# A change to a kernel

A Trainium2 kernel in raw Bass. Each change is traced through the code before it is run; then its result is given, and at the end why.

## The inputs

From the reference program:

~~~python
kernel_name = 'mk_flamingo_gated_d4_seqx_r8_027d01'
~~~

The reference program's inputs, by name, type and shape:

~~~text
x: float32 [32, 128, 128]
ctx_1024: float32 [32, 77, 128]
g_xattn: float32 [4]
g_ffn: float32 [4]
L0_xattn_Wq: float32 [128, 128]
L0_xattn_bq: float32 [128]
L0_xattn_Wk: float32 [128, 128]
L0_xattn_bk: float32 [128]
L0_xattn_Wv: float32 [128, 128]
L0_xattn_bv: float32 [128]
L0_xattn_Wo: float32 [128, 128]
L0_xattn_bo: float32 [128]
L0_ffn_router_w: float32 [8, 128]
L0_ffn_w1: float32 [8, 128, 512]
L0_ffn_w2: float32 [8, 512, 128]
L1_xattn_sim_alpha: float32 [1]
L1_xattn_sim_beta: float32 [1]
L1_ffn_router_w: float32 [8, 128]
L1_ffn_router_b: float32 [8]
L1_ffn_w1: float32 [8, 128, 512]
L1_ffn_b1: float32 [8, 512]
L1_ffn_w2: float32 [8, 512, 128]
L1_ffn_b2: float32 [8, 128]
L1_ffn_gamma: float32 [128]
L1_ffn_beta: float32 [128]
L2_xattn_Wq: float32 [128, 128]
L2_xattn_Wk: float32 [128, 128]
L2_xattn_Wv: float32 [128, 128]
L2_xattn_Wo: float32 [128, 128]
L2_ffn_m1: float32 [128, 64]
L2_ffn_m2: float32 [64, 8, 64]
L2_ffn_mb: float32 [8, 64]
L2_ffn_w1: float32 [128, 8, 64]
L2_ffn_w2: float32 [64, 8, 128]
L2_ffn_b2: float32 [128]
L3_xattn_gamma_media: float32 [128]
L3_xattn_beta_media: float32 [128]
L3_xattn_gamma_lat: float32 [128]
L3_xattn_beta_lat: float32 [128]
L3_xattn_Wq: float32 [128, 1024]
L3_xattn_bq: float32 [1024]
L3_xattn_Wkv: float32 [128, 2048]
L3_xattn_bkv: float32 [2048]
L3_xattn_Wo: float32 [1024, 128]
L3_xattn_bo: float32 [128]
L3_ffn_Wg: float32 [128, 8]
L3_ffn_Ws1: float32 [128, 256]
L3_ffn_Ws3: float32 [128, 256]
L3_ffn_Ws2: float32 [256, 128]
L3_ffn_We1: float32 [8, 128, 256]
L3_ffn_We3: float32 [8, 128, 256]
L3_ffn_We2: float32 [8, 256, 128]
~~~

## The kernel

This version passes the check below. Parts that the changes do not touch are left out, as marked.

~~~python
from contextlib import ExitStack
import concourse.bass as bass
from concourse import mybir
ALU = mybir.AluOpType
ACT = mybir.ActivationFunctionType
AX = mybir.AxisListType
F32 = mybir.dt.float32
BF16 = mybir.dt.bfloat16
F32R = mybir.dt.float32r
B = 32
S = 128
D = 128
KC = 77
HEADS = 16
DK = D // HEADS
HG = 4
NG = HEADS // HG
GB = 4
NGB = B // GB
GT = GB * S
E0, F0 = 8, 512
MX, MY, ML = 8, 64, 64
E3, F3 = 8, 256
H3 = 8
KV = KC + S
EPS = 1e-5
VPAD = D // HG + DK
DEPTH = 6
HALVES = 2
HBATCH = B // HALVES
TILE = 256
TILES = HBATCH * S * 2 // TILE + E0 - 1
SLOTS = TILES * TILE
PGROUPS = HBATCH // GB
SLOT_ROWS = 23
def wait(eng, sem, value):
    if isinstance(value, int) and value <= 0:
        return
    eng.wait_ge(sem, value)
def pipeline(eng, step, n=B, looped=None):
    looped = n - 2 if looped is None else looped
# ... lines 42 to 44 left out
    with eng.Fori(0, (looped - 2) // 2) as i:
        step(i * 2 + 2, 0, True, True, True)
        step(i * 2 + 3, 1, True, True, True)
    for i in range(looped, n - 2):
        step(i, i % 2, True, True, True)
# ... lines 50 to 62 stand in the diff
def row_of(ap):
    return ap.partition_broadcast(128)
def column_of(ap):
    return ap.rearrange("(p a) -> p a", a=1)
def allocate(nc, ctx):
    def sb(name, shape, dtype=F32):
        return ctx.enter_context(nc.sbuf_tensor(name, shape, dtype))
    m = Memory()
    m.x = sb("x_residual", [S, B, D])
    m.ctx = sb("context_rows", [KC, B, D])
    m.ctx_t = sb("context_transposed", [D, B * KC])
    m.moments = sb("x_moments", [S, B, 6])
    m.mean2 = sb("x_mean_doubled", [S, B])
    m.halves = sb("x_halves_difference", [S, B])
    m.var = sb("x_variance", [S, B])
# ... lines 78 to 83 stand in the diff
    m.one = sb("one", [128, 1])
    m.ident = sb("identity", [128, 128])
    m.ident_bf = sb("identity_bf16", [128, 128], BF16)
    m.group_mask = sb("head_in_group_mask", [128, HG])
    m.gate = sb("tanh_gates", [128, 8])
    m.down = sb("descending_count", [128, 128])
    m.earlier = sb("earlier_rows", [128, 128], BF16)
    m.all_ones = sb("all_ones", [128, 128], BF16)
# ... lines 92 to 94 left out
    m.scattered = {n: [ctx.enter_context(nc.semaphore(f"scattered_{h}_ffn{n}")) for h in range(HALVES)] for n in (0, 3)}
    m.gathered = {n: [ctx.enter_context(nc.semaphore(f"gathered_{k}_ffn{n}")) for k in range(4)] for n in (0, 3)}
    m.zeros = sb("zeros", [128, SLOT_ROWS, D])
    m.sorted_x = [nc.dram_tensor(f"sorted_x_{h}", (SLOTS, D), F32, kind="Internal").ap() for h in range(HALVES)]
    m.sorted_y = [nc.dram_tensor(f"sorted_y_{h}", (SLOTS, D), F32, kind="Internal").ap() for h in range(HALVES)]
    m.psum = ctx.enter_context(nc.psum_tensor("psum", [128, 8, 512], F32))
    m.wq0, m.wk0, m.wv0, m.wo0 = (sb(f"L0_w{c}", [D, D]) for c in "qkvo")
    m.wq2, m.wk2, m.wv2, m.wo2 = (sb(f"L2_w{c}_transposed", [D, D]) for c in "qkvo")
# ... lines 103 to 106 left out
    m.router_t = sb("L0_router_transposed", [D, E0])
# ... lines 108 to 139 left out
def prepare(nc, ctx, m, a):
    def sem(name):
        return ctx.enter_context(nc.semaphore(name))
# ... lines 143 to 148 left out
    m.scratch_cleared = sem("scratch_cleared")
# ... lines 150 to 154 left out
    with nc.Block() as block:
# ... lines 156 to 220 left out
        def _(pe):
# ... lines 222 to 233 left out
            nc.tensor.transpose(m.psum[:, 1, 0:E0], m.router_raw[:, :], m.ident[0:E0, 0:E0]).then_inc(tr_done, 1)
        @block.vector
        def _(dve):
            dve.wait_ge(ident_ready, 1)
            nc.vector.tensor_copy(m.ident_bf[:, :], m.ident[:, :]).then_inc(identb_ready, 1)
            nc.vector.tensor_reduce(m.group_mask[:, :], m.ident[:, :].rearrange("p (j h d) -> p h j d", h=HG, d=DK),
                                    AX.XY, ALU.add).then_inc(mask_ready, 1)
# ... lines 241 to 244 left out
            for b in range(B):
                dve.wait_ge(x_loaded[b * LOADS_X // B], 16)
                nc.vector.bn_stats(m.moments[:, b, :], m.x[:, b, :])
            dve.wait_ge(tanh_done, 1)
            nc.vector.tensor_scalar(m.row_bo0[:, :], m.row_bo0[:, :], m.gate[:, 0:1], None, ALU.mult).then_inc(gated, 1)
# ... lines 250 to 258 stand in the diff
    dve.wait_ge(parts_ready, before * 4 + 3)
# ... lines 260 to 282 stand in the diff
        xn = sb("xn", [S, 2, D])
        xt = sb("xt", [D, 2, S])
        qt = sb("qt", [D, 2, S])
        ktm = sb("kt_masked", [D, 2, HG, KC])
        vpad = sb("v_padded", [KC, 2, HEADS, VPAD])
        e = sb("exp_scores", [S, 2, HEADS, KC])
        negmax = sb("negated_max", [S, 2, n_rec], BF16)
        total = sb("softmax_sum", [S, 2, n_rec])
# ... lines 291 to 302 left out
        with nc.Block() as block:
            @block.gpsimd
            def _(pool):
                clear(pool)
                nc.gpsimd.memset(vpad[:, :, :, :], 0.0).then_inc(s["zeroed"], 1)
                def step(b, par, front, middle, back, tail):
                    if ahead(b, front):
                        wait(pool, s["v_in_psum"], b + 1)
                        nc.gpsimd.tensor_copy(cts[:, par, :], m.ctx_t[:, bass.ds((b + 2) * KC, KC)]).then_inc(s["ct_ready"], 1)
                    if front and layer == 0:
# ... lines 313 to 318 stand in the diff
                            heads = slice(g * HG, (g + 1) * HG)
                            rec = recip[:, par, :].unsqueeze(1) if over_heads else recip[:, par, heads].unsqueeze(2)
# ... lines 321 to 327 stand in the diff
                nc.scalar.activation(m.sd[:, :], m.var[:, :], ACT.Sqrt, bias=m.eps[:, 0:1]).then_inc(s["sd_ready"], 1)
                preload(nc, m, ACT.Exp)
                def copy_group(b, g):
                    wait(act, s["pt_in_psum"], (b - 1) * NG + g + 1)
                    wait(act, s["ot_in_psum"], b - 1)
                    nc.scalar.copy(pt[:, g * HG:(g + 1) * HG, :],
# ... lines 334 to 339 stand in the diff
                        if layer == 0:
                            nc.scalar.activation(ot[:, :], m.psum[:, 7, 0:S], ACT.Identity,
                                                 bias=m.bias_columns[:, 2:3]).then_inc(s["ot_ready"], 1)
                        else:
                            nc.scalar.copy(ot[:, :], m.psum[:, 7, 0:S]).then_inc(s["ot_ready"], 1)
                    if front:
                        wait(act, s["xt_in_psum"], b + 2)
                        wait(act, s["proj_in_psum"], b)
                        nc.scalar.copy(xt[:, nxt, :], m.psum[:, 6, 0:S]).then_inc(s["xt_ready"], 1)
# ... lines 349 to 351 left out
                    if middle:
                        wait(act, s["shifted"], b + 1)
                        wait(act, s["pt_in_psum"], (b - 1) * NG)
                        nc.scalar.activation(e[:, par, :, :].rearrange("p (j h) k -> p j (h k)", h=HG),
                                             m.psum[:, 0:NG, 0:HG * KC], ACT.Exp, scale=DK ** -0.5).then_inc(s["exp_ready"], 1)
                    if front:
                        wait(act, s["proj_in_psum"], b + 2)
                        wait(act, s["scores_done"], b)
                        if layer == 0:
                            nc.scalar.activation(qt[:, nxt, :], m.psum[:, 6, S:2 * S], ACT.Identity,
                                                 bias=m.bias_columns[:, 0:1]).then_inc(s["q_ready"], 1)
                        else:
                            nc.scalar.copy(qt[:, nxt, :], m.psum[:, 6, S:2 * S]).then_inc(s["q_ready"], 1)
                    if middle:
                        if isinstance(b, int) and b == 0:
                            act.wait_ge(s["zeroed"], 1)
                        wait(act, s["v_in_psum"], b + 1)
                        wait(act, s["ot_in_psum"], b - 1)
                        nc.scalar.copy(vpad[:, par, :, 0:DK], m.psum[0:KC, 6, 3 * S:4 * S].rearrange("p (h d) -> p h d", d=DK))\
# ... lines 371 to 384 stand in the diff
                        nc.vector.tensor_reduce(per_row(negmax, par), scores_view(), AX.XY if over_heads else AX.X,
                                                ALU.max, negate=True).then_inc(s["negmax_ready"], 1)
                    if tail:
                        wait(dve, s["y_done"], b - 1)
                        if layer == 0:
# ... lines 390 to 395 stand in the diff
                        nc.vector.tensor_copy(pt[:, 2 * HG:3 * HG, :], m.psum[0:KC, 4, :].rearrange("p (h s) -> p h s", s=S)).then_inc(pt_read[2], 1)
                    if front:
                        wait(dve, s["q_ready"], b + 2)
                        wait(dve, s["v_ready"], b + 1)
                        kin = m.psum[:, 6, 2 * S:2 * S + KC].unsqueeze(1).to_broadcast([D, HG, KC])
                        mask = m.group_mask[:, :].unsqueeze(2).to_broadcast([D, HG, KC])
                        nc.vector.scalar_tensor_tensor(ktm[:, nxt, :, :], kin, m.bias_columns[:, 1:2] if layer == 0 else 0.0,
                                                       mask, ALU.add, ALU.mult).then_inc(s["k_ready"], 1)
                    if ahead(b, front):
# ... lines 405 to 410 stand in the diff
                            wait(dve, s["sum_ready"], b)
                            nc.vector.tensor_tensor(partial[:, 0:8, :], e[:, par, 0:8, :], e[:, par, 8:16, :], ALU.add).then_inc(s["half_sums"], 1)
# ... lines 413 to 417 left out
                            nc.vector.tensor_tensor(total[:, par, :], partial[:, 12, :], partial[:, 13, :], ALU.add).then_inc(s["sum_ready"], 1)
                        else:
                            nc.vector.tensor_reduce(total[:, par, :], e[:, par, :, :], AX.X, ALU.add).then_inc(s["sum_ready"], 1)
                        wait(dve, s["sum_ready"], b + 1)
                        wait(dve, s["probs_ready"], (b - 1) * NG)
# ... lines 423 to 431 stand in the diff
                    if g >= 2:
# ... lines 433 to 438 stand in the diff
                    last.then_inc(s["pt_in_psum"], 1)
                def projections(b, par, nxt, front, middle):
# ... lines 441 to 448 left out
                    if front:
                        nc.tensor.matmul(m.psum[:, 6, S:2 * S], wq[:, :], xt[:, nxt, :], start=True, stop=True)
                        wait(pe, s["ct_ready"], b + 2)
                        nc.tensor.matmul(m.psum[:, 6, 2 * S:2 * S + KC], wk[:, :], cts[:, nxt, :], start=True, stop=True)\
# ... lines 453 to 458 stand in the diff
                        wait(pe, s["exp_ready"], b)
                        for j in range(NG):
                            rows = slice(32 * j, 32 * j + 32)
                            last = nc.tensor.matmul(m.psum[:, j, 0:HG * KC], qt[rows, par, :],
                                                    ktm[rows, par, :, :].rearrange("p h k -> p (h k)"), start=True, stop=True)
                        last.then_inc(s["scores_done"], 1)
                    if front:
# ... lines 466 to 468 left out
                        wait(pe, s["v_ready"], b)
# ... lines 470 to 475 stand in the diff
                    if back:
                        transposes(b, nxt, 0)
                        transposes(b, nxt, 1)
                    if middle:
                        wait(pe, s["negmax_ready"], b + 1)
                        for j in range(NG):
                            nm = negmax[:, par, :]
                            nm = nm.unsqueeze(1) if over_heads else nm[:, j * HG:(j + 1) * HG].unsqueeze(2)
                            last = nc.tensor.matmul(m.psum[:, j, 0:HG * KC].rearrange("p (h k) -> p h k", k=KC), m.ident_bf[:, :],
                                                    nm.to_broadcast([S, HG, KC]), start=False, stop=True, skip_group_check=True)
# ... lines 486 to 488 left out
                    if back:
                        transposes(b, nxt, 2)
                        transposes(b, nxt, 3)
# ... lines 492 to 508 stand in the diff
            return ctx.enter_context(nc.sbuf_tensor(f"{name}_ffn{layer}", shape, dtype))
        self.layer = layer
        self.xn = sb("xn", [S, B, D])
        self.xts = sb("xt", [D, B * S if layer == 3 else 2 * GT])
        self.probs = sb("probs", [S, HALVES, HBATCH, E0])
        self.work, self.rec = sb("work", [S, HBATCH]), sb("weight_recip", [S, HBATCH])
        self.top = sb("top_probs", [S, 2, HBATCH])
        self.pick = sb("pick", [S, 2, HBATCH, E0])
        self.either = sb("picked_either", [S, HALVES, HBATCH * E0], BF16)
        self.total = sb("batch_totals", [S, E0, HBATCH])
        self.before = sb("before_in_batch", [S, E0, HBATCH])
        self.upto = sb("running_totals", [S, E0, HBATCH])
        self.count_i = sb("expert_tiles_int", [S, E0], mybir.dt.int32)
        self.count = sb("expert_tiles", [S, E0])
        self.first = sb("expert_first_tile", [S, E0])
        self.last = sb("expert_tiles_upto", [S, E0])
        self.rank = sb("slot_by_expert", [S, E0, HBATCH])
        self.product = sb("slot_products", [S, HBATCH, E0])
        self.slot_f = sb("slot_float", [S, 2, HBATCH])
        self.slot = sb("slot", [S, HALVES, 2, HBATCH], mybir.dt.uint32)
        self.weight = sb("expert_weight", [S, HALVES, 2, HBATCH])
        self.work_row = sb("tile_experts_passed", [1, TILES])
        self.passed = sb("tile_passed", [1, TILES, E0])
        self.expert = sb("tile_expert", [1, HALVES, TILES], mybir.dt.int32)
def pick_experts(nc, m, r, half, link, picked):
    p, wide = r.probs[:, half, :, :], [S, HBATCH, E0]
    def spread(t):
        return t.unsqueeze(2).to_broadcast(wide)
    down = m.down[:, 0:E0].unsqueeze(1).to_broadcast(wide)
    if r.layer == 0:
        link(nc.vector.tensor_reduce(r.work[:, :], p, AX.X, ALU.add))
        link(nc.vector.reciprocal(r.rec[:, :], r.work[:, :]))
        link(nc.vector.tensor_tensor(p, p, spread(r.rec[:, :]), ALU.mult))
    else:
        link(nc.vector.tensor_scalar(p, p, 1.0, None, ALU.add))
        link(nc.vector.reciprocal(p, p))
    for k in range(2):
        pk = r.pick[:, k, :, :]
        link(nc.vector.tensor_reduce(r.top[:, k, :], p, AX.X, ALU.max))
        link(nc.vector.tensor_tensor(pk, p, spread(r.top[:, k, :]), ALU.is_ge))
        link(nc.vector.tensor_tensor(pk, pk, down, ALU.mult))
        link(nc.vector.tensor_reduce(r.work[:, :], pk, AX.X, ALU.max))
        link(nc.vector.tensor_tensor(pk, pk, spread(r.work[:, :]), ALU.is_equal))
        if k == 0:
            link(nc.vector.scalar_tensor_tensor(p, pk, -4.0, p, ALU.mult, ALU.add))
    nc.vector.tensor_tensor(r.either[:, half, :].rearrange("p (b e) -> p b e", e=E0), r.pick[:, 0, :, :], r.pick[:, 1, :, :], ALU.add).then_inc(picked, 1)
def weigh_experts(nc, m, r, half, link):
    gate = m.gate[:, 4 + r.layer:5 + r.layer]
    link(nc.vector.scalar_tensor_tensor(r.work[:, :], r.top[:, 0, :], 1e-9 if r.layer == 0 else 0.0, r.top[:, 1, :], ALU.add, ALU.add))
    link(nc.vector.reciprocal(r.rec[:, :], r.work[:, :]))
    link(nc.vector.tensor_scalar(r.rec[:, :], r.rec[:, :], gate, 1.0 if r.layer == 0 else 1.0 / 3.0, ALU.mult, ALU.mult))
    link(nc.vector.tensor_tensor(r.weight[:, half, :, :], r.top[:, :, :], r.rec[:, :].unsqueeze(1).to_broadcast([S, 2, HBATCH]), ALU.mult))
def place_in_slots(nc, m, r, half, link, ranked):
    by_expert = [S, E0, HBATCH]
    link(nc.vector.tensor_tensor_scan(r.upto[:, :, :].rearrange("p e b -> p (e b)"), m.continues[:, :],
                                      r.total[:, :, :].rearrange("p e b -> p (e b)"), 0.0, ALU.mult, ALU.add))
    link(nc.vector.tensor_scalar(r.count_i[:, :], r.upto[:, :, HBATCH - 1], float(TILE - 1), None, ALU.add))
    link(nc.vector.tensor_scalar(r.count_i[:, :], r.count_i[:, :], TILE.bit_length() - 1, None, ALU.logical_shift_right))
    link(nc.vector.tensor_copy(r.count[:, :], r.count_i[:, :]))
    link(nc.vector.tensor_tensor_scan(r.last[:, :], m.ones8[:, :], r.count[:, :], 0.0, ALU.mult, ALU.add))
    link(nc.vector.tensor_tensor(r.first[:, :], r.last[:, :], r.count[:, :], ALU.subtract))
    link(nc.vector.tensor_tensor(r.upto[:, :, :], r.upto[:, :, :], r.total[:, :, :], ALU.subtract))
    link(nc.vector.scalar_tensor_tensor(r.rank[:, :, :], r.first[:, :].unsqueeze(2).to_broadcast(by_expert), float(TILE), r.upto[:, :, :],
                                        ALU.mult, ALU.add))
    link(nc.vector.tensor_tensor(r.rank[:, :, :], r.rank[:, :, :], r.before[:, :, :], ALU.add))
    for k in range(2):
        link(nc.vector.tensor_tensor(r.product[:, :, :], r.rank[:, :, :].rearrange("p e b -> p b e"), r.pick[:, k, :, :], ALU.mult))
        link(nc.vector.tensor_reduce(r.slot_f[:, k, :], r.product[:, :, :], AX.X, ALU.add))
    nc.vector.tensor_copy(r.slot[:, half, :, :], r.slot_f[:, :, :]).then_inc(ranked, 1)
def expert_of_tiles(nc, m, r, half, link, known):
    link(nc.vector.tensor_tensor(r.passed[:, :, :], m.tile_number[:, :].unsqueeze(2).to_broadcast([1, TILES, E0]),
                                 r.last[0:1, :].unsqueeze(1).to_broadcast([1, TILES, E0]), ALU.is_ge))
    link(nc.vector.tensor_reduce(r.work_row[:, :], r.passed[:, :, :], AX.X, ALU.add))
    nc.vector.tensor_scalar(r.expert[:, half, :], r.work_row[:, :], float(E0 - 1), None, ALU.min).then_inc(known, 1)
def sparse_experts(nc, m, sem, layer, r, router_t, packed, shared_weights, clear, out=None):
# ... lines 584 to 586 left out
    shared = shared_weights is not None
# ... lines 588 to 593 left out
    s = {n: sem(f"{n}_ffn{layer}") for n in names.split()}
    scattered, gathered = m.scattered[layer], m.gathered[layer]
    tile_loaded = [s[f"tile_loaded_{k}"] for k in range(DEPTH)]
    y_stored = [s[f"y_stored_{k}"] for k in range(2)]
    gate = m.gate[:, 4 + layer:5 + layer]
# ... lines 599 to 605 stand in the diff
            return ctx.enter_context(nc.sbuf_tensor(f"{name}_ffn{layer}", shape, dtype))
        xn, xts, probs, top, either, slot, weight, expert = r.xn, r.xts, r.probs, r.top, r.either, r.slot, r.weight, r.expert
# ... lines 608 to 610 left out
        silu = sb("silu", [128, 2, TILE]) if layer == 3 else None
# ... lines 612 to 626 left out
        with nc.Block() as block:
            @block.sync
            def _(sync):
# ... lines 630 to 634 left out
                def load(n):
                    k, half, j = n % DEPTH, n // TILES, n % TILES
                    if j == 0:
                        wait(sync, s["tiles_known"], half + 1 - PLACED)
# ... lines 639 to 641 left out
                    sync.dma_start(w[:, k, :], packed[bass.ds(e, 1)].rearrange("o p c -> p (o c)")).then_inc(tile_loaded[k], 16)
                    if j == 0:
                        sync.wait_ge(scattered[half], 16 * 2 * HBATCH)
# ... lines 645 to 648 left out
                if out is not None:
                    for g in range(NGB):
                        sync.wait_ge(s["combined"], (g + 1) * GB)
                        if shared:
                            sync.wait_ge(s["shared_added"], g + 1)
                        rows = slice(g * GB, (g + 1) * GB)
                        sync.dma_start(out[rows].rearrange("b s d -> s b d"), m.x[:, rows, :]).then_inc(s["stored"], 16)
                    sync.wait_ge(s["stored"], 16 * NGB)
# ... lines 657 to 663 stand in the diff
                        for k in range(2):
                            nc.gpsimd.indirect_dma_start(m.sorted_x[half][:, :], bass.IndirectOffsetOnAxis(slot[:, half, k, b:b + 1], 0),
                                                         xn[:, half * HBATCH + b, :], None).then_inc(scattered[half], 16)
                for half in range(HALVES):
# ... lines 668 to 670 left out
                    for b in range(HBATCH):
# ... lines 672 to 674 left out
                        for k in range(2):
                            nc.gpsimd.indirect_dma_start(yg[:, n % 4, k, :], None, m.sorted_y[half][:, :],
                                                         bass.IndirectOffsetOnAxis(slot[:, half, k, b:b + 1], 0)).then_inc(gathered[n % 4], 16)
            @block.scalar
            def _(act):
                act.wait_ge(s["var_ready"], 1)
                nc.scalar.activation(m.sd[:, :], m.var[:, :], ACT.Sqrt, bias=m.eps[:, 0:1]).then_inc(s["sd_ready"], 1)
                preload(nc, m, ACT.Exp)
                def exponent(half):
                    act.wait_ge(s["exp_wanted"], half + 1 - PLACED)
                    nc.scalar.activation(probs[:, half, :, :], probs[:, half, :, :], ACT.Exp,
# ... lines 686 to 693 stand in the diff
                        exponent(g // PGROUPS - 1)
                exponent(HALVES - 1)
                preload(nc, m, ACT.Gelu if layer == 0 else ACT.Silu)
# ... lines 697 to 728 left out
            def _(dve):
# ... lines 730 to 733 left out
                for g in range(FIRST_GROUP, NGB):
                    for t in range(GB):
                        at = g * GB + t
                        ins = nc.vector.tensor_scalar(xn[:, at, :], m.x[:, at, :], m.rstd[:, at:at + 1], m.shift[:, at:at + 1], ALU.mult, ALU.add)
                    ins.then_inc(s["xn_ready"], 1)
                count_links = [0]
                def link(ins):
                    count_links[0] += 1
                    ins.then_inc(s["link"], 1)
                    dve.wait_ge(s["link"], count_links[0])
                for half in range(PLACED, HALVES):
                    p = probs[:, half, :, :]
                    raw = logits_of(half).rearrange("p (b e) -> p b e", e=E0)
# ... lines 747 to 908 left out
    def link(ins):
        count[0] += 1
        assert count[0] <= length
        ins.then_inc(sem, 1)
        wait(eng, sem, done * length + count[0])
    return link
def competitive_attention(nc, m, sem, clear):
# ... lines 916 to 920 left out
    with ExitStack() as ctx:
        def sb(name, shape, dtype=F32):
            return ctx.enter_context(nc.sbuf_tensor(f"{name}_xattn1", shape, dtype))
        xn = sb("xn", [S, 2, GB, D])
# ... lines 925 to 935 left out
        with nc.Block() as block:
# ... lines 937 to 955 left out
            def _(act):
# ... lines 957 to 961 left out
                def step(g, par, front, middle, back):
                    nxt = 1 - par
                    if front:
                        wait(act, s["xt_in_psum"], g)
                        wait(act, s["xn_used"], g)
                        for t in range(GB):
                            at = (g + 1) * GB + t
                            ins = nc.scalar.activation(xn[:, nxt, t, :], m.x[:, at, :], ACT.Identity, scale=m.rstd[:, bass.ds(at, 1)],
                                                       bias=m.shift[:, bass.ds(at, 1)])
# ... lines 971 to 1075 left out
def dense_feed_forward(nc, m, sem, clear):
# ... lines 1077 to 1081 left out
    with ExitStack() as ctx:
        def sb(name, shape, dtype=F32):
            return ctx.enter_context(nc.sbuf_tensor(f"{name}_ffn1", shape, dtype))
        xn = sb("xn", [S, 2, GB, D])
# ... lines 1086 to 1091 left out
        mean2, halves, var, sd, rstd, shift = (sb(n, [S, GB]) for n in ("z_mean2", "z_halves", "z_var", "z_sd", "z_rstd", "z_shift"))
# ... lines 1093 to 1106 left out
                        nc.gpsimd.tensor_tensor(xv, xv, row_beta[:, :].unsqueeze(1).to_broadcast(wide), ALU.add).then_inc(s["moved"], 1)
# ... lines 1108 to 1221 left out
        def sb(name, shape, dtype=F32):
            return ctx.enter_context(nc.sbuf_tensor(f"{name}_ffn2", shape, dtype))
        xn = sb("xn", [S, 2, D])
# ... lines 1225 to 1228 left out
        top = sb("top_logit", [S, MX])
# ... lines 1230 to 1338 left out
                        nc.tensor.matmul(m.psum[:, 1 + par, :], low[:, par, :], m2[:, :], start=True, stop=True).then_inc(s["logits_in_psum"], 1)
# ... lines 1340 to 1353 left out
def latent_attention(nc, m, sem, r, clear):
# ... lines 1355 to 1364 left out
    with ExitStack() as ctx:
        def sb(name, shape, dtype=F32):
            return ctx.enter_context(nc.sbuf_tensor(f"{name}_xattn3", shape, dtype))
# ... lines 1368 to 1373 left out
        c_mean2, c_half, c_var, c_sd, c_rstd, c_shift = (sb(f"context_{n}", [KC, B]) for n in ("mean2", "half", "var", "sd", "rstd", "shift"))
        l_var, l_sd, l_scale, l_shift = (sb(f"latent_{n}", [S, B]) for n in ("var", "sd", "scale", "shift"))
# ... lines 1376 to 1383 left out
        total, recip = sb("softmax_sum", [S, 2, H3]), sb("softmax_recip", [S, 2, H3])
        ptc, ptl = sb("probs_t_context", [KC, H3 * S]), sb("probs_t_latents", [S, H3 * S])
        c = sb("heads_out", [D, H3, S])
        HB = 2
# ... lines 1388 to 1390 left out
        EARLY = HBATCH - GB
        ROUTE, LATE = EARLY + 1, HBATCH + 1
        TRANSPOSE_STEPS = (ROUTE + 2, ROUTE + 3, ROUTE + 4, LATE + 2)
        RANK = LATE + 3
        SCATTER = RANK + 2
        PER_STEP = 3
        scattered = m.scattered[3][0]
        def route_logits_at(b):
            return m.psum[:, 7, 384 + b * E0:384 + (b + 1) * E0]
        with nc.Block() as block:
# ... lines 1401 to 1431 left out
            def _(act):
# ... lines 1433 to 1446 left out
                def step(b, par, front, middle, back):
# ... lines 1448 to 1466 left out
                    if middle:
                        wait(act, s["pt_in_psum"], (b - 1) * 4)
                        wait(act, s["recip_ready"], b - 1)
                        for h in range(H3):
                            if h % HH == 0:
                                wait(act, s["shift_bias_ready"], b * 2 + h // HH + 1)
                            ins = nc.scalar.activation(e[:, par, h, :], m.psum[:, h // HB, (h % HB) * KV:(h % HB + 1) * KV], ACT.Exp,
# ... lines 1474 to 1480 left out
                    if isinstance(b, int) and b in (ROUTE, LATE):
                        lo, hi = (0, EARLY) if b == ROUTE else (EARLY, HBATCH)
# ... lines 1483 to 1488 left out
            def _(dve):
# ... lines 1490 to 1541 left out
                count_links = [0]
                def link(ins):
                    count_links[0] += 1
                    ins.then_inc(s["route_link"], 1)
                    dve.wait_ge(s["route_link"], count_links[0])
                def full(b, par, front, middle, back):
# ... lines 1548 to 1559 left out
                        nc.vector.tensor_copy(r.before[:, :, :], m.psum[:, 5, 0:HBATCH * E0].rearrange("p (b e) -> p e b", e=E0)).then_inc(s["route_counts_read"], 1)
# ... lines 1561 to 1568 left out
                    if at in (ROUTE + 1, LATE + 1):
                        lo, hi = (0, EARLY) if at == ROUTE + 1 else (EARLY, HBATCH)
                        rstd_of_x(nc, m, dve, s["route_sd"], s["route_rstd"], s["route_shift"], lo, hi, 0 if lo == 0 else 1)
                        for n in range(lo, hi):
                            ins = nc.vector.tensor_scalar(r.xn[:, n, :], m.x[:, n, :], m.rstd[:, n:n + 1], m.shift[:, n:n + 1], ALU.mult, ALU.add)
# ... lines 1574 to 1582 left out
                        expert_of_tiles(nc, m, r, 0, link, s["route_known"])
# ... lines 1584 to 1595 left out
                    if back:
# ... lines 1597 to 1601 left out
                        moved = nc.vector.bn_stats(m.moments[:, b - 1, :], m.x[:, b - 1, :])
# ... lines 1603 to 1607 left out
            def _(pe):
# ... lines 1609 to 1635 left out
                def route_logits(g):
# ... lines 1637 to 1715 left out
def store(nc, m, a, sem):
    stored = sem("stored")
# ... lines 1718 to 1722 left out
def program(nc, a, last_phase=99, first_phase=0):
    with ExitStack() as ctx:
        m = allocate(nc, ctx)
        previous = []
        def phase(build, *args, **more):
            held = []
            def sem(name):
                held.append(nc.alloc_semaphore(name))
                return held[-1]
            def clear(pool):
                for old in previous:
                    pool.sem_clear(old)
            build(nc, m, sem, *args, clear, **more)
            for old in previous:
# ... lines 1737 to 1753 stand in the diff
            with ExitStack() as held:
                r = Routing(nc, held, 3)
                phase(latent_attention, r)
                phase(sparse_experts, 3, r, m.wg3, a["L3_ffn_packed"], (a["L3_ffn_Ws1"], a["L3_ffn_Ws3"], a["L3_ffn_Ws2"]), out=a["out"])
        if last_phase < 8:
            store(nc, m, a, lambda n: ctx.enter_context(nc.semaphore(n)))
_OUTS = [((B, S, D), "float32")]
def kernel(**inputs):
# ... lines 1762 to 1774 left out
    for name in inputs:
        v = _np.ascontiguousarray(inputs[name])
        arrays[f"in_{name}_dram"] = v
        args[name] = nc.dram_tensor(f"in_{name}_dram", v.shape, _mybir.dt.from_np(v.dtype), kind="ExternalInput").ap()
    for i, (shape, dtype) in enumerate(_OUTS):
        args["out"] = nc.dram_tensor(f"out_{i}_dram", shape, _mybir.dt.from_np(_np.dtype(dtype)), kind="ExternalOutput").ap()
# ... lines 1781 to 1783 left out
~~~

## The check

Each version is built for the chip and then run in the instruction-level simulator with its race detector on. The run must end, and the outputs must be finite and agree with the reference within bounds. A version can fail by a data race, a semaphore race, a deadlock, NaN or inf, wrong values, a read of memory that it has not written, or a refusal by the build. The simulator fills memory that was never written with NaN and refuses most reads of bytes that still belong to an earlier tile. The race detector takes semaphore waits and drains, with what follows from them, as order. Queue order serves between TensorE's matmuls and transposes, except in the row-tile case below; on another engine it does not order a compute instruction's write after an earlier compute instruction's read, whatever the distance. It also counts as data races, when nothing orders them, two engines on one PSUM bank and 32-partition quadrant, reads included; two matmuls from different row tiles of one tiling mode into one bank and quadrant; and two Pool instructions in which different Q7 cores both read or both write the same 16 partitions, the cores being counted from each operand's start partition. A wait on an engine's compute instruction covers its earlier compute instructions. Most reads of SBUF or PSUM bytes last written under another tensor's name are refused, padding included.

## Change 1, to the kernel above

~~~diff
--- before.py
+++ after.py
@@ -50,13 +50,14 @@
     step(n - 2, 0, True, True, True)
     step(n - 1, 1, False, True, True)
     step(n, 0, False, False, True)
-def pipeline4(eng, step, n=B):
+def pipeline4(eng, step, n=B, looped=None):
+    looped = n - 2 if looped is None else looped
     for i in range(-1, 4):
         step(i, i % 2, True, i >= 0, i >= 1, i >= 2)
-    with eng.Fori(0, (n - 6) // 2) as i:
+    with eng.Fori(0, (looped - 4) // 2) as i:
         step(i * 2 + 4, 0, True, True, True, True)
         step(i * 2 + 5, 1, True, True, True, True)
-    for i in range(n - 2, n + 2):
+    for i in range(looped, n + 2):
         step(i, i % 2, i < n - 1, i < n, i <= n, True)
 class Memory:
     pass
@@ -78,6 +79,7 @@
     m.sd = sb("x_deviation", [S, B])
     m.rstd = sb("x_rstd", [S, B])
     m.shift = sb("x_shift", [S, B])
+    m.mean2_2, m.halves2, m.var2, m.sd2, m.rstd2, m.shift2 = (sb(f"x_second_{n}", [S, HBATCH]) for n in ("mean", "halves", "var", "sd", "rstd", "shift"))
     m.eps = sb("layernorm_eps", [128, 1])
     m.unused = sb("unused_outputs", [128, 32])
     m.unused_columns = iter(range(32))
@@ -250,9 +252,12 @@
 def preload(nc, m, func):
     column = next(m.unused_columns)
     nc.scalar.activation(m.unused[:, column:column + 1], m.one[:, 0:1], func)
-def variance_of_x(nc, m, dve, parts_ready, var_ready, lo=0, hi=B, before=0):
+def variance_of_x(nc, m, dve, parts_ready, var_ready, lo=0, hi=B, before=0, second=False):
     even_mean, even_m2, odd_mean, odd_m2 = (m.moments[:, lo:hi, c] for c in (1, 2, 4, 5))
-    mean2, halves, var = m.mean2[:, lo:hi], m.halves[:, lo:hi], m.var[:, lo:hi]
+    if second:
+        mean2, halves, var = m.mean2_2[:, lo:hi], m.halves2[:, lo:hi], m.var2[:, lo:hi]
+    else:
+        mean2, halves, var = m.mean2[:, lo:hi], m.halves[:, lo:hi], m.var[:, lo:hi]
     nc.vector.tensor_tensor(mean2, even_mean, odd_mean, ALU.add).then_inc(parts_ready, 1)
     nc.vector.tensor_tensor(halves, even_mean, odd_mean, ALU.subtract).then_inc(parts_ready, 1)
     nc.vector.tensor_tensor(var, even_m2, odd_m2, ALU.add).then_inc(parts_ready, 1)
@@ -260,23 +265,39 @@
     nc.vector.scalar_tensor_tensor(halves, halves, 0.25, halves, ALU.mult, ALU.mult).then_inc(parts_ready, 1)
     dve.wait_ge(parts_ready, before * 4 + 4)
     nc.vector.scalar_tensor_tensor(var, var, 1.0 / D, halves, ALU.mult, ALU.add).then_inc(var_ready, 1)
-def rstd_of_x(nc, m, dve, sd_ready, rstd_ready, shift_ready, lo=0, hi=B, before=0):
+def rstd_of_x(nc, m, dve, sd_ready, rstd_ready, shift_ready, lo=0, hi=B, before=0, second=False):
     dve.wait_ge(sd_ready, before + 1)
-    nc.vector.reciprocal(m.rstd[:, lo:hi], m.sd[:, lo:hi]).then_inc(rstd_ready, 1)
+    if second:
+        rstd, shift, mean2, sd = m.rstd2[:, lo:hi], m.shift2[:, lo:hi], m.mean2_2[:, lo:hi], m.sd2[:, lo:hi]
+    else:
+        rstd, shift, mean2, sd = m.rstd[:, lo:hi], m.shift[:, lo:hi], m.mean2[:, lo:hi], m.sd[:, lo:hi]
+    nc.vector.reciprocal(rstd, sd).then_inc(rstd_ready, 1)
     dve.wait_ge(rstd_ready, before + 1)
-    nc.vector.scalar_tensor_tensor(m.shift[:, lo:hi], m.mean2[:, lo:hi], -0.5, m.rstd[:, lo:hi], ALU.mult, ALU.mult).then_inc(shift_ready, 1)
+    nc.vector.scalar_tensor_tensor(shift, mean2, -0.5, rstd, ALU.mult, ALU.mult).then_inc(shift_ready, 1)
     dve.wait_ge(shift_ready, before + 1)
-def head_attention(nc, m, sem, layer, w, clear):
+def head_attention(nc, m, sem, layer, w, r, clear):
     over_heads = layer == 2
     wq, wk, wv, wo = w
     n_rec = KC if over_heads else HEADS
     names = ("sd_ready rstd_ready shift_ready xn_ready xt_in_psum xt_ready proj_in_psum q_ready k_ready "
              "parts_ready var_ready scores_done negmax_ready shifted exp_ready sum_ready recip_ready probs_ready pt_in_psum "
              "ct_ready half_sums v_in_psum ot_in_psum ot_ready v_ready y_done x_done bias_added zeroed "
-             "pt_read_0 pt_read_1 pt_read_2 pt_read_3")
+             "pt_read_0 pt_read_1 pt_read_2 pt_read_3 "
+             "route_moments route_parts route_var route_sd route_rstd route_shift route_xn route_xt_in_psum route_xts route_logits route_logits_read "
+             "route_exp_wanted route_exp route_link route_picked route_counted route_counts_read route_ranked route_known")
     s = {n: sem(f"{n}_{layer}") for n in names.split()}
     pt_read = [s[f"pt_read_{g}"] for g in range(NG)]
     gate = m.gate[:, layer:layer + 1]
+    routes = r is not None
+    EARLY = HBATCH - GB
+    ROUTE, LATE = EARLY + 2, HBATCH + 2
+    TRANSPOSE_STEPS = (ROUTE + 2, ROUTE + 3, ROUTE + 4, LATE + 1)
+    LOGITS_STEPS = tuple(t + 2 for t in TRANSPOSE_STEPS)
+    EXP = LOGITS_STEPS[-1]
+    PICK, PLACE = EXP + 1, EXP + 2
+    SCATTER = PLACE + 1
+    PER_STEP = 3
+    looped = EARLY if routes else B - 2
     with ExitStack() as ctx:
         def sb(name, shape, dtype=F32):
             return ctx.enter_context(nc.sbuf_tensor(f"{name}_{layer}", shape, dtype))
@@ -313,6 +334,13 @@
                         wait(pool, s["xn_ready"], b + 2)
                         nc.gpsimd.tensor_tensor(m.x[:, b + 1, :], m.x[:, b + 1, :], m.row_bo0[:, :],
                                                 ALU.add).then_inc(s["bias_added"], 1)
+                    if routes and isinstance(b, int) and b >= SCATTER:
+                        if b == SCATTER:
+                            pool.wait_ge(m.scratch_cleared, 16 * (HALVES * SLOTS // (128 * SLOT_ROWS)))
+                            pool.wait_ge(s["route_ranked"], 1)
+                        for pair in range((b - SCATTER) * PER_STEP, 2 * HBATCH if b == B + 1 else (b - SCATTER + 1) * PER_STEP):
+                            nc.gpsimd.indirect_dma_start(m.sorted_x[0][:, :], bass.IndirectOffsetOnAxis(r.slot[:, 0, pair % 2, pair // 2:pair // 2 + 1], 0),
+                                                         r.xn[:, pair // 2, :], None).then_inc(m.scattered[layer][0], 16)
                     if middle:
                         wait(pool, s["recip_ready"], b + 1)
                         for g in range(NG):
@@ -321,7 +349,7 @@
                             nc.gpsimd.tensor_tensor(e[:, par, heads, :], e[:, par, heads, :], rec.to_broadcast([S, HG, KC]),
                                                     ALU.mult).then_inc(s["probs_ready"], 1)
                 nc.gpsimd.tensor_copy(cts[:, 0, :], m.ctx_t[:, 0:KC]).then_inc(s["ct_ready"], 1)
-                pipeline4(pool, step)
+                pipeline4(pool, step, looped=looped)
             @block.scalar
             def _(act):
                 act.wait_ge(s["var_ready"], 1)
@@ -334,6 +362,12 @@
                                    m.psum[0:KC, 4 + g % 2, :].rearrange("p (h s) -> p h s", s=S)).then_inc(pt_read[g], 1)
                 def step(b, par, front, middle, back, tail):
                     nxt = 1 - par
+                    at = b if routes and isinstance(b, int) else None
+                    if at is not None and at - 1 in TRANSPOSE_STEPS:
+                        g = TRANSPOSE_STEPS.index(at - 1)
+                        act.wait_ge(s["route_xt_in_psum"], g + 1)
+                        wait(act, s["route_logits"], g - 1)
+                        nc.scalar.copy(r.xts[:, g % 2 * GT:(g % 2 + 1) * GT], m.psum[:, 4, :]).then_inc(s["route_xts"], 1)
                     if tail:
                         wait(act, s["ot_in_psum"], b - 1)
                         wait(act, s["y_done"], b - 2)
@@ -371,14 +405,28 @@
                             .then_inc(s["v_ready"], 1)
                     if back:
                         copy_group(b, 3)
-                pipeline4(act, step)
+                    if at in (ROUTE, LATE):
+                        lo, hi = (0, EARLY) if at == ROUTE else (EARLY, HBATCH)
+                        act.wait_ge(s["route_var"], 1 if at == ROUTE else 2)
+                        nc.scalar.activation(m.sd2[:, lo:hi], m.var2[:, lo:hi], ACT.Sqrt, bias=m.eps[:, 0:1]).then_inc(s["route_sd"], 1)
+                        preload(nc, m, ACT.Exp)
+                    if at == EXP:
+                        act.wait_ge(s["route_exp_wanted"], 1)
+                        nc.scalar.activation(r.probs[:, 0, :, :], r.probs[:, 0, :, :], ACT.Exp).then_inc(s["route_exp"], 1)
+                pipeline4(act, step, looped=looped)
                 preload(nc, m, ACT.Sqrt)
             @block.vector
             def _(dve):
                 variance_of_x(nc, m, dve, s["parts_ready"], s["var_ready"])
                 rstd_of_x(nc, m, dve, s["sd_ready"], s["rstd_ready"], s["shift_ready"])
+                count_links = [0]
+                def link(ins):
+                    count_links[0] += 1
+                    ins.then_inc(s["route_link"], 1)
+                    dve.wait_ge(s["route_link"], count_links[0])
                 def step(b, par, front, middle, back, tail):
                     nxt = 1 - par
+                    at = b if routes and isinstance(b, int) else None
                     if middle:
                         wait(dve, s["scores_done"], b + 1)
                         wait(dve, s["shifted"], b - 1)
@@ -390,6 +438,17 @@
                             wait(dve, s["bias_added"], b - 1)
                         nc.vector.scalar_tensor_tensor(m.x[:, b - 2, :], m.psum[:, 7, S:2 * S], gate, m.x[:, b - 2, :],
                                                        ALU.mult, ALU.add).then_inc(s["x_done"], 1)
+                    if at == EXP:
+                        dve.wait_ge(s["route_logits"], PGROUPS)
+                        raw = m.psum[:, 7, 256:256 + HBATCH * E0].rearrange("p (b e) -> p b e", e=E0)
+                        link(nc.vector.tensor_reduce(r.top[:, 0, :], raw, AX.X, ALU.max))
+                        nc.vector.tensor_tensor(r.probs[:, 0, :, :], raw, r.top[:, 0, :].unsqueeze(2).to_broadcast([S, HBATCH, E0]),
+                                                ALU.subtract).then_inc(s["route_exp_wanted"], 1)
+                    if at == PLACE:
+                        dve.wait_ge(s["route_counted"], 1)
+                        nc.vector.tensor_copy(r.before[:, :, :], m.psum[:, 7, 256:256 + HBATCH * E0].rearrange("p (b e) -> p e b", e=E0)).then_inc(s["route_counts_read"], 1)
+                        nc.vector.tensor_copy(r.total[:, :, :], m.psum[:, 7, 256 + HBATCH * E0:256 + 2 * HBATCH * E0].rearrange("p (b e) -> p e b", e=E0))\
+                            .then_inc(s["route_counts_read"], 1)
                     if back:
                         wait(dve, s["pt_in_psum"], (b - 1) * NG + 3)
                         wait(dve, s["ot_in_psum"], b - 1)
@@ -405,6 +464,25 @@
                         wait(dve, s["xt_in_psum"], b + 1)
                         nc.vector.tensor_scalar(xn[:, par, :], m.x[:, b + 2, :], m.rstd[:, bass.ds(b + 2, 1)],
                                                 m.shift[:, bass.ds(b + 2, 1)], ALU.mult, ALU.add).then_inc(s["xn_ready"], 1)
+                    if at in (ROUTE, LATE):
+                        lo, hi = (0, EARLY) if at == ROUTE else (EARLY, HBATCH)
+                        dve.wait_ge(s["route_moments"], 1 if at == ROUTE else 2)
+                        variance_of_x(nc, m, dve, s["route_parts"], s["route_var"], lo, hi, 0 if at == ROUTE else 1, True)
+                    if at in (ROUTE + 1, LATE + 1):
+                        lo, hi = (0, EARLY) if at == ROUTE + 1 else (EARLY, HBATCH)
+                        rstd_of_x(nc, m, dve, s["route_sd"], s["route_rstd"], s["route_shift"], lo, hi, 0 if lo == 0 else 1, True)
+                        for n in range(lo, hi):
+                            ins = nc.vector.tensor_scalar(r.xn[:, n, :], m.x[:, n, :], m.rstd2[:, n:n + 1], m.shift2[:, n:n + 1], ALU.mult, ALU.add)
+                        ins.then_inc(s["route_xn"], 1)
+                    if at == PICK:
+                        dve.wait_ge(s["route_exp"], 1)
+                        pick_experts(nc, m, r, 0, link, s["route_picked"])
+                    if at == PLACE:
+                        dve.wait_ge(s["route_counts_read"], 2)
+                        place_in_slots(nc, m, r, 0, link, s["route_ranked"])
+                    if at == PLACE + 1:
+                        weigh_experts(nc, m, r, 0, link)
+                        expert_of_tiles(nc, m, r, 0, link, s["route_known"])
                     if middle:
                         wait(dve, s["exp_ready"], b + 1)
                         if over_heads:
@@ -423,9 +501,11 @@
                         nc.vector.reciprocal(recip[:, par, :], total[:, par, :]).then_inc(s["recip_ready"], 1)
                     if tail:
                         wait(dve, s["x_done"], b - 1)
-                        nc.vector.bn_stats(m.moments[:, b - 2, :], m.x[:, b - 2, :])
+                        moved = nc.vector.bn_stats(m.moments[:, b - 2, :], m.x[:, b - 2, :])
+                        if at in (ROUTE - 1, LATE - 1):
+                            moved.then_inc(s["route_moments"], 1)
                 nc.vector.tensor_scalar(xn[:, 0, :], m.x[:, 0, :], m.rstd[:, 0:1], m.shift[:, 0:1], ALU.mult, ALU.add).then_inc(s["xn_ready"], 1)
-                pipeline4(dve, step)
+                pipeline4(dve, step, looped=looped)
             @block.tensor
             def _(pe):
                 def transposes(b, nxt, g):
@@ -433,6 +513,8 @@
                         wait(pe, pt_read[g - 2], b)
                     else:
                         wait(pe, pt_read[g + 2], b - 1)
+                    if g == 0 and routes and isinstance(b, int) and b - 1 in TRANSPOSE_STEPS:
+                        pe.wait_ge(s["route_xts"], TRANSPOSE_STEPS.index(b - 1) + 1)
                     wait(pe, s["probs_ready"], (b - 1) * NG + g + 1)
                     for h in range(HG):
                         last = nc.tensor.transpose(m.psum[0:KC, 4 + g % 2, h * S:(h + 1) * S], e[:, nxt, g * HG + h, :], m.ident[:, :])
@@ -453,6 +535,7 @@
                             .then_inc(s["proj_in_psum"], 1)
                 def step(b, par, front, middle, back, tail):
                     nxt = 1 - par
+                    at = b if routes and isinstance(b, int) else None
                     if middle:
                         wait(pe, s["q_ready"], b + 1)
                         wait(pe, s["k_ready"], b + 1)
@@ -470,6 +553,18 @@
                         nc.tensor.transpose(m.psum[:, 6, 0:S], xn[:, nxt, :], m.ident[:, :]).then_inc(s["xt_in_psum"], 1)
                     if tail:
                         wait(pe, s["ot_ready"], b - 1)
+                        if at in LOGITS_STEPS:
+                            g = LOGITS_STEPS.index(at)
+                            pe.wait_ge(s["route_xts"], g + 1)
+                            for t in range(GB):
+                                mm = nc.tensor.matmul(m.psum[:, 7, 256 + (g * GB + t) * E0:256 + (g * GB + t + 1) * E0],
+                                                      r.xts[:, g % 2 * GT + t * S:g % 2 * GT + (t + 1) * S], m.router_t[:, :], start=True, stop=True)
+                            mm.then_inc(s["route_logits"], 1)
+                        if at == PLACE:
+                            pe.wait_ge(s["route_picked"], 1)
+                            nc.tensor.matmul(m.psum[:, 7, 256:256 + HBATCH * E0], m.earlier[:, :], r.either[:, 0, :], start=True, stop=True)
+                            nc.tensor.matmul(m.psum[:, 7, 256 + HBATCH * E0:256 + 2 * HBATCH * E0], m.all_ones[:, :], r.either[:, 0, :], start=True, stop=True)\
+                                .then_inc(s["route_counted"], 1)
                         nc.tensor.matmul(m.psum[:, 7, S:2 * S], ot[:, :], wo[:, :], start=True, stop=True).then_inc(s["y_done"], 1)
                     if over_heads:
                         projections(b, par, nxt, front, middle)
@@ -492,17 +587,28 @@
                         wait(pe, s["v_ready"], b)
                         wait(pe, s["x_done"], b - 1)
                         wait(pe, s["ot_ready"], b - 1)
+                        if at == EXP:
+                            pe.wait_ge(s["route_exp_wanted"], 1)
+                        if at == PLACE:
+                            pe.wait_ge(s["route_counts_read"], 2)
                         for pair in ((0, 1), (2, 3)):
                             for g in pair:
                                 wait(pe, pt_read[g], b)
                             for h in range(HG):
                                 for g in pair:
-                                    at = (g * HG + h) * VPAD - h * DK
-                                    lhs = vpad[:, nxt, :, :].rearrange("p h c -> p (h c)")[:, at:at + 32]
+                                    col = (g * HG + h) * VPAD - h * DK
+                                    lhs = vpad[:, nxt, :, :].rearrange("p h c -> p (h c)")[:, col:col + 32]
                                     last = nc.tensor.matmul(m.psum[32 * g:32 * g + 32, 7, 0:S], lhs, pt[:, g * HG + h, :],
                                                             start=(h == 0), stop=(h == HG - 1), skip_group_check=True)
                         last.then_inc(s["ot_in_psum"], 1)
-                pipeline4(pe, step)
+                    if at in TRANSPOSE_STEPS:
+                        g = TRANSPOSE_STEPS.index(at)
+                        pe.wait_ge(s["route_xn"], 1 if g < PGROUPS - 1 else 2)
+                        wait(pe, pt_read[2], b)
+                        for t in range(GB):
+                            mm = nc.tensor.transpose(m.psum[:, 4, t * S:(t + 1) * S], r.xn[:, g * GB + t, :], m.ident[:, :])
+                        mm.then_inc(s["route_xt_in_psum"], 1)
+                pipeline4(pe, step, looped=looped)
 class Routing:
     def __init__(self, nc, ctx, layer):
         def sb(name, shape, dtype=F32):
@@ -599,7 +705,7 @@
     LOADS = 2
     NTILES = HALVES * TILES
     LAG = 4
-    PLACED = 1 if layer == 3 else 0
+    PLACED = 1
     FIRST_GROUP = PLACED * PGROUPS
     with ExitStack() as ctx:
         def sb(name, shape, dtype=F32):
@@ -657,7 +763,6 @@
             @block.gpsimd
             def _(pool):
                 clear(pool)
-                pool.wait_ge(m.scratch_cleared, 16 * (HALVES * SLOTS // (128 * SLOT_ROWS)))
                 for half in range(PLACED, HALVES):
                     pool.wait_ge(s["ranked"], half + 1 - PLACED)
                     for b in range(HBATCH):
@@ -686,8 +791,8 @@
                                          scale=1.0 if layer == 0 else -1.0).then_inc(s["exp_ready"], 1)
                 for g in range(FIRST_GROUP, NGB):
                     act.wait_ge(s["xt_in_psum"], g + 1 - FIRST_GROUP)
-                    if g >= 2 and not shared:
-                        act.wait_ge(s["logits_in_psum"], g - 1)
+                    if g - FIRST_GROUP >= 2 and not shared:
+                        act.wait_ge(s["logits_in_psum"], g - 1 - FIRST_GROUP)
                     at = g if shared else g % 2
                     nc.scalar.copy(xts[:, at * GT:(at + 1) * GT], m.psum[:, 6 + g % 2, :]).then_inc(s["xts_ready"], 1)
                     if g % PGROUPS == 0 and g > FIRST_GROUP:
@@ -1737,17 +1842,17 @@
                 nc.release_semaphore(old)
             previous[:] = held
         prepare(nc, ctx, m, a)
-        if first_phase < 1 <= last_phase:
-            phase(head_attention, 0, (m.wq0, m.wk0, m.wv0, m.wo0))
         if first_phase < 2 <= last_phase:
             with ExitStack() as held:
-                phase(sparse_experts, 0, Routing(nc, held, 0), m.router_t, a["L0_ffn_packed"], None)
+                r = Routing(nc, held, 0)
+                phase(head_attention, 0, (m.wq0, m.wk0, m.wv0, m.wo0), r)
+                phase(sparse_experts, 0, r, m.router_t, a["L0_ffn_packed"], None)
         if first_phase < 3 <= last_phase:
             phase(competitive_attention)
         if first_phase < 4 <= last_phase:
             phase(dense_feed_forward)
         if first_phase < 5 <= last_phase:
-            phase(head_attention, 2, (m.wq2, m.wk2, m.wv2, m.wo2))
+            phase(head_attention, 2, (m.wq2, m.wk2, m.wv2, m.wo2), None)
         if first_phase < 6 <= last_phase:
             phase(controller_feed_forward)
         if first_phase < 7 <= last_phase:
~~~

### Trace

1. The hunks in order.
   - `pipeline4` gains `looped`.
   - Six `x_second_*` tensors [S,16] are added.
   - `variance_of_x` and `rstd_of_x` gain `second`.
   - `head_attention` takes `r`, 19 semaphores and the step constants.
   - Pool gets scatters of `r.xn` to `sorted_x[0]`.
   - ACT gets a copy of bank 4 to `r.xts`, Sqrt on `sd2`, and Exp on `r.probs`.
   - DVE gets statistics, `r.xn`, pick, place and weigh, reading bank 7 columns 256:512.
   - PE gets transposes into bank 4, and logits and counts into bank 7; `at` becomes `col`.
   - `sparse_experts` has `PLACED = 1`, loses the `scratch_cleared` wait, and shifts a `logits_in_psum` wait.
   - `program` holds one `Routing` over both layer-0 phases.

2. Constants: EARLY=12, ROUTE=14, LATE=18, transposes at 16,17,18,19, logits at 18,19,20,21, EXP=21, PICK=22, PLACE=23, SCATTER=24. With looped=12 the Fori makes (12-4)//2=4 trips, steps 4..11, then 12..33 run unrolled. Every route step is an int. Layer 2 uses looped=30: 13 trips, then 30..33, equal to the former form.

3. Are the moments complete? At b=13 the tail writes moments[11] and increments `route_moments`; b=17 writes moments[15]. ROUTE reads 0:12, LATE reads 12:16. Both wait first. The wait covers earlier `bn_stats`. `parts_ready` waits are 3 and 4, then 7 and 8; increments are four per call, so they match.

4. Does the second norm damage rows still needed by attention? Attention reads `m.rstd[:, bass.ds(b + 2, 1)]`; the route writes `rstd2`, `shift2`, `sd2`, at most column 15 of 16. No overlap. ACT at the end of step 14 waits `route_var` 1, which DVE issues in step 14 before its `exp_ready` wait. DVE step 15 waits `route_sd` 1, and the later pair is 18 and 19. No cycle. The rows of x read there were already covered by `wait(dve, s["x_done"], b - 1)` in earlier tails.

5. Bank 4. At the end of PE step 16, `wait(pe, pt_read[2], b)` means DVE has read group 2 of this step; group 0 was waited in the pair loop. Four transposes fill 512 columns. ACT at the start of step 17 waits `route_xt_in_psum` 1 and copies. PE step 17 `transposes(b, nxt, 0)` waits `route_xts` 1 before writing bank 4 again; b=20 waits 4. Group 1 uses bank 5. For g=3, PE step 19 waits `route_xn` 2, given by DVE in step 19, which needs `route_sd` 2 from ACT step 18. ACT step 20 is not needed by any of these, so nothing loops.

6. `r.xts` has two halves. For g=2, ACT step 19 waits `route_logits` 1, which PE step 18 gives after reading half 0. For g=3, step 20 waits 2 from PE step 19. PE step 21 waits `route_xts` 4, given at ACT step 20. Each overwrite follows its reader.

7. Bank 7, shared by three engines. Logits are written after `wait(pe, s["ot_ready"], b - 1)`, so ACT's read of columns 0:S is over. DVE's previous read of y was covered by `wait(pe, s["x_done"], b - 1)` before the preceding ot. At EXP, DVE waits `route_logits` 4, reads twice, and PE holds ot until `route_exp_wanted` 1; ACT reads bank 7 again only after `ot_in_psum`. Could PE's y matmul of step 21 meet DVE's raw read? DVE first executes its x update after `y_done` 20, and y is issued after the logits, so the raw read follows y.

8. Do later start flags spoil the stored logits? Every logits matmul is a single start/stop product, and the Trainium skill's PSUM page says `first_mm` clears bits, not data. Columns 256:384 are disjoint from 0:256. No accumulation group is open at that point, since each ot group closes within its step. All these matmuls use K above 64, hence full rows; the score row tiles stay in banks 0 to 3.

9. PLACE. PE step 23 waits `route_picked` 1 from DVE step 22, which waits `route_exp` from ACT step 21, which waits `route_exp_wanted` from DVE step 21. The counts overwrite logits already read. Totals take 384:512, exactly the bank's end. DVE waits `route_counted`, copies twice; PE's ot waits 2, and DVE waits 2 before placing. Operands are bf16 on both sides and VectorE never takes two PSUM inputs.

10. DVE same-engine hazards. The VectorE page warns that queue order does not protect a read after a write. `r.top` is linked before the subtract; the subtract's read of it is covered before pick overwrites it, through exp_wanted, ACT, `route_exp`. Pick, place and weigh are linked throughout. `r.last`, `r.work` and `r.rec` are reused only after linked readers.

11. Scatter. At b=24 Pool waits `scratch_cleared` 64 (2·5888/2944=4 DMAs) and `route_ranked` 1; the latter covers `r.xn`, written earlier on DVE. Pairs 0..2 at 24, 24..26 at 32, 27..31 at 33: 32 DMAs, 512 on `scattered[0][0]`, equal to the sparse wait 16·2·16. The next phase normalises rows 16 up and routes half 1 only. The removed wait is subsumed: Pool has passed the same one earlier in layer 0, and sync reads after `scattered`.

12. Sparse layer 0 with PLACED=1: FIRST_GROUP=4. ACT waits `xt_in_psum` 1..4; at g=6 it waits `logits_in_psum` 1, g=7 waits 2, slot g%2, so the slot's reader is done. The g=4 exponent is skipped and `exponent(1)` waits 1. The unshared PE and DVE lines are left out; nothing printed contradicts them. Half 0 of slot, weight and expert was written under the same `Routing` names.

13. Space and resources. `Routing` for layer 0 is about 28 KB (xn 16384, xts 4096, probs and pick 1024 each, the rest small), beside about 30 KB of head tensors. Latent attention already holds a Routing larger by 12288 bytes. The whole total cannot be formed. Persistent growth is 384 bytes. Head semaphores become 33+19=52, released by phase. `preload` takes two more of 32 columns; its callers are partly left out.

14. Values: raw minus max, then Exp with scale 1, then layer-0 normalisation in `pick_experts`, matching `scale=1.0 if layer == 0`. `m.x` rows already contain the bias, since the x update waits `bias_added` before adding.

15. Forecast: no fault follows from the printed lines. The riskiest new access is PE's reuse of bank 7 around the DVE reads of logits and counts; `pe.wait_ge(s["route_exp_wanted"], 1)` and `pe.wait_ge(s["route_counts_read"], 2)` close it. What remains are unseen sparse waits and resource counts. A pass is expected.

Verdict before the run: it passes the check (chance of passing: 85 in 100).

### Result

The version passed the check. It also gave the right result on a Trainium2 chip.

## Why change 1 passed

A near version deadlocked:

~~~text
DeadlockException: Deadlock detected!
simulate(): machine quiescent with 22 timeline(s) still parked — deadlock:
  core 0 I-1667: parked on SemWait { wait: SyncWait { sync_type: semaphore, id: 156, ant_name: Some("y_done_0"), wait_mode: sem_ge_imm, wait_value: Some(16), wait_reg: None }, receive_overhead_ns: 11 }
  core 0 I-2874: parked on SemWait { wait: SyncWait { sync_type: semaphore, id: 154, ant_name: Some("ot_ready_0"), wait_mode: sem_ge_imm, wait_value: Some(16), wait_reg: None }, receive_overhead_ns: 29 }
[cut]
~~~

From that version to this one:

~~~diff
--- before.py
+++ after.py
@@ -597,6 +597,6 @@
                             for h in range(HG):
                                 for g in pair:
-                                    at = (g * HG + h) * VPAD - h * DK
-                                    lhs = vpad[:, nxt, :, :].rearrange("p h c -> p (h c)")[:, at:at + 32]
+                                    col = (g * HG + h) * VPAD - h * DK
+                                    lhs = vpad[:, nxt, :, :].rearrange("p h c -> p (h c)")[:, col:col + 32]
                                     last = nc.tensor.matmul(m.psum[32 * g:32 * g + 32, 7, 0:S], lhs, pt[:, g * HG + h, :],
                                                             start=(h == 0), stop=(h == HG - 1), skip_group_check=True)
~~~

The easiest place to break is the name `at` in the TensorE `step`. It is set to `b` at the top and tested last by `if at in TRANSPOSE_STEPS:`, after the loop over heads. The passing version calls the loop's column offset `col`, so `at` still holds the step number.

The near version assigns the offset to `at`. `VPAD` is 128 // 4 + 8 = 40, so the last pass (g = 3, h = 3) leaves 15 * 40 - 24 = 576. The transpose steps are 16, 17, 18 and 19, so the test fails whenever `back` ran, and the routing transposes are never emitted.

ScalarE then stops at the start of step 17 on `act.wait_ge(s["route_xt_in_psum"], g + 1)`, value 1. That stands before its copy giving the 16th `ot_ready`. TensorE waits in step 17 on `wait(pe, s["ot_ready"], b - 1)`, value 16, before the matmul giving the 16th `y_done`. VectorE waits in step 17 on `wait(dve, s["y_done"], b - 1)`, also 16.

Both values are the printed ones. The ScalarE wait is in the part cut off, so it is likely, derived from the code. The deciding rule is Python scoping in the code: one function-local name cannot hold both step number and offset.

The trace in hindsight. The forecast was right. But step 1 only lists "`at` becomes `col`", and no later step tests that the name survives the head loop until the transpose test. Steps 5 and 6 take the transposes as emitted, which is true only because of that rename; their handshake counts do hold: `route_xts` 1 to 4, `route_logits` 1 and 2. Step 7 and step 9 close the real risk on bank 7. Steps 12 and 13 rest partly on left-out lines: the unshared sparse waits, the total space, some callers of `preload`, and the head tensors' size. The passing run and build settle those doubts, and the chip run gave the right result.

To carry over. When a builder function gains a local that guards which instructions are emitted, check that no later line in that function reassigns the name before its last test. A skipped producer leaves its waiters parked.
